# A change to a kernel

A Trainium2 kernel in raw Bass. Each change is traced through the code before it is run; then its result is given, and at the end why.

## The inputs

From the reference program:

~~~python
kernel_name = 'mk_macaron_d1_jaxref_r8_90f93d'
~~~

The reference program's inputs, by name, type and shape:

~~~text
L0_attn_input_sequence: float32 [4, 1024, 128]
L0_attn_Wk: float32 [128, 128]
L0_attn_bk: float32 [128]
L0_attn_gk: float32 [128]
L0_attn_betak: float32 [128]
L0_attn_Wq: float32 [128, 128]
L0_attn_bq: float32 [128]
L0_attn_gq: float32 [128]
L0_attn_betaq: float32 [128]
L0_attn_Wv: float32 [128, 128]
L0_attn_bv: float32 [128]
L0_attn_gv: float32 [128]
L0_attn_betav: float32 [128]
L0_ffn_wqkv: float32 [2, 128, 1536]
L0_ffn_q_scale: float32 [2, 64]
L0_ffn_k_scale: float32 [2, 64]
L0_ffn_wo: float32 [2, 512, 128]
L0_ffn_ln_g: float32 [2, 128]
L0_ffn_ln_b: float32 [2, 128]
L0_ffn_w1: float32 [2, 128, 682]
L0_ffn_b1: float32 [2, 682]
L0_ffn_w2: float32 [2, 341, 128]
L0_ffn_b2: float32 [2, 128]
~~~

## The kernel

This version passes the check below. Parts that the changes do not touch are left out, as marked.

~~~python
from contextlib import ExitStack
import numpy as np
import concourse.bass as bass
from concourse import mybir
ALU = mybir.AluOpType
ACT = mybir.ActivationFunctionType
AX = mybir.AxisListType.X
F32 = mybir.dt.float32
BF16 = mybir.dt.bfloat16
F32R = mybir.dt.float32r
P = 128
DIM = 128
HEADS = 8
DH = 64
WIN = 64
INNER = HEADS * DH
HID = DIM * 4 * 2 // 3
DEPTH = 2
SEQS = 4
SLEN = 1024
TILES = SLEN // P
ITERS = DEPTH * SEQS
NT = ITERS * TILES
PAIRS = HEADS // 2
CH = [(0, 128), (128, 128), (256, HID - 256)]
EPS = 1e-5
QK_SCALE = float(DH) ** 0.5
HALF = TILES // 2
TH, QKV, TQK, ATT, WO, FFN_IN = 1, 2, 4, 5, 6, 7
BURST = TILES + FFN_IN - 1
LAST = (ITERS - 1) * TILES + BURST
KQV, LN_OUT, LN_IN = 0, 3 * TILES, 4 * TILES
SLOTS = 5 * TILES
class Tile:
    def __init__(self, c, stack):
        self.c = c
        self.i = c % TILES
        self.first = stack * NT
    def count(self, back=0, every=1, unit=1):
        return ((self.c - back + self.first) // every + 1) * unit
    def powers(self, skew):
        return self.c + (skew - QKV) + self.first // NT * (NT + FFN_IN - QKV - 1)
    def loads(self):
        return self.c // TILES // SEQS + (self.first // NT * DEPTH + 1)
def need(eng, sem, count):
    if count > 0:
        eng.wait_ge(sem, count)
def pipeline(step, stack, after=None):
    def tile_of(g):
        def f(skew):
            c = g - skew
            return Tile(c, stack) if 0 <= c < NT else None
        return f
    def burst_of(g):
        if (g - BURST) % TILES or g < BURST:
            return None
        return (g - BURST) // TILES + stack * ITERS
    for g in range(LAST + 2):
        step(tile_of(g), burst_of(g), burst_of(g - 1))
        if after:
            after(g)
AHEAD = TILES + 1
DRAIN = NT + QKV
ROWS = SEQS * TILES
def row(g):
    return (g, *divmod(g, TILES)) if 0 <= g < ROWS else None
def prepared(g, j):
    s, r = divmod(g + AHEAD - j, TILES)
    return s if r == 0 and 1 <= s < SEQS else None
def build(nc, x_in, w_attn, b_attn, kq_gain, v_gain, wqkv, qk_gain, wo_in, ln_gb, w1_in, b1_in, w2_in,
          b2_in, rope_in, mask_in, ident_in, out):
    stream = nc.dram_tensor("stream", [DEPTH + 1, SEQS, SLEN + 1, DIM], F32, kind="Internal").ap()
    rope_d = nc.dram_tensor("rope_d", [DEPTH, P, TILES, 2, 2, DH], F32, kind="Internal").ap()
    qkv_d = nc.dram_tensor("qkv_d", [DEPTH, P, 2, 3 * INNER], F32, kind="Internal").ap()
    w1_d = nc.dram_tensor("w1_d", [DEPTH, P, 2, 2 * HID], F32, kind="Internal").ap()
    mid = nc.dram_tensor("mid", [SEQS, SLEN, DIM], F32, kind="Internal").ap()
    with ExitStack() as ctx:
        def sb(name, shape, dt=F32):
            return ctx.enter_context(nc.sbuf_tensor(name, shape, dt))
        def ps(name, cols):
            return ctx.enter_context(nc.psum_tensor(name, [P, cols], F32))
        def sem(name):
            return ctx.enter_context(nc.semaphore(name))
        def sems(name, n):
            return [sem(f"{name}{k}") for k in range(n)]
        ident = sb("ident", [P, P])
# ... lines 87 to 108 left out
        x_att = sb("x_att", [P, TILES, DIM])
        x_mid = sb("x_mid", [P, TILES, DIM])
        x_b2 = sb("x_b2", [P, TILES, DIM])
        x_new = sb("x_new", [P, TILES, DIM])
        h = sb("h", [P, 4, DIM])
        hT = sb("hT", [P, 2, 2, P])
        sq = sb("sq", [P, 2 * INNER])
# ... lines 116 to 131 left out
        pT = sb("pT", [P, HEADS, P])
# ... lines 133 to 141 left out
        v_g = sb("v_g", [P, TILES, DIM])
        x_2 = sb("x_2", [P, TILES, DIM])
        x_2b = sb("x_2b", [P, TILES, DIM])
        pT2 = sb("pT2", [P, TILES, P])
# ... lines 146 to 156 left out
        QK = ps("QK", 1024)
        VB = ps("VB", 512)
        SC = ps("SC", 1024)
        TO = ps("TO", 1536)
        TT, OB = TO[:, 0:1024], TO[:, 1024:1536]
# ... lines 162 to 218 left out
        s_h2T = sem("s_h2T")
        s_h2l = sem("s_h2l")
        s_w1 = sem("s_w1")
        s_gelu = sem("s_gelu")
        s_act2 = sem("s_act2")
        s_w2 = sem("s_w2")
        s_xn = sem("s_xn")
        s_st = sem("s_st")
        g_in = sems("g_in", SEQS)
        g_fin = sems("g_fin", SEQS)
        g_st = sem("g_st")
        g_mv = sem("g_mv")
        g_ve = sem("g_ve")
        g_rs = sem("g_rs")
        g_y = sem("g_y")
        g_sto = sem("g_sto")
        g_ld = sem("g_ld")
        g_x1 = sem("g_x1")
        g_sti = sem("g_sti")
# ... lines 238 to 259 left out
        g_pT = sem("g_pT")
        g_o = sem("g_o")
        g_rl = sem("g_rl")
        g_x2 = sem("g_x2")
        g_sto2 = sem("g_sto2")
        g_mvo = sem("g_mvo")
        g_rso = sem("g_rso")
        g_nbo = sem("g_nbo")
        g_on = sem("g_on")
        g_mid = sems("g_mid", SEQS)
        g_new = sems("g_new", SEQS)
        g_out = sem("g_out")
        block = ctx.enter_context(nc.Block())
        arrived = (x_att, x_mid, x_b2, x_2)
        kept = (v_g, x_2, pT2, pT)
        half_step = (x_att, x_mid, x_b2, sq)
        y_in = gelu[:].rearrange("p a (t c) -> p (a t) c", c=DIM)
        rope_raw = probs[:].rearrange("p b h k -> p (b h k)")
        staged = act2[:].rearrange("p a b c -> p (a b c)")
        w_1raw = staged[:, 0:DEPTH * 2 * HID].rearrange("p (l n) -> p l n", l=DEPTH)
        w_1ln = staged[:, DEPTH * 2 * HID:2 * DEPTH * 2 * HID].rearrange("p (l n) -> p l n", l=DEPTH)
        own_cols, prev_cols = (buf[:].rearrange("p b n -> p (b n)") for buf in (v_own, v_prev))
        third = 3 * INNER
        qkv_raw = [own_cols[:, 0:third], prev_cols[:, 2 * INNER:2 * INNER + third]]
        rope_of = [(rope[:, 0:HALF].rearrange("p t a b d -> p t (a b d)"),
# ... lines 285 to 294 left out
        def x_m(s):
            return x_mid if s else x_2b
        def y_n(s):
            return y_in if s else pT2
        def z_n(s):
            return z if s else z_0
# ... lines 301 to 303 left out
        x_o = (x_2, x_2b)
        def fr(ap):
            return ap.bitcast(F32R)
        def product(mm, dst, left, right):
            for k, (a, b) in enumerate(((0, 0), (0, 1), (1, 0))):
                last = mm(dst, fr(left(a)), fr(right(b)), start=(k == 0), stop=(k == 2))
            return last
        def flat(buf):
            return buf[:].rearrange("p t c -> p (t c)") if len(buf.shape) == 3 else buf[:]
        def tokens(buf):
            return buf[:] if len(buf.shape) == 3 else buf[:].rearrange("p (t c) -> p t c", t=TILES)
        def banks(k):
            src = QK if k % 2 == 0 else TT
            return src[:, 0:512], src[:, 512:1024]
        def summed():
            o = TO[:, 512:1536].rearrange("q (e x) -> q e x", e=2)[:, :, 0:PAIRS * (DH + 1)]
            return o.rearrange("q e (c d) -> q e c d", d=DH + 1)
        def qk(ap):
            return ap.rearrange("p (t h d) -> p t h d", t=2, d=DH)
        def rows(ap):
            return ap.rearrange("(t p) c -> p t c", p=P)
        def stack_done(eng, stack):
            eng.wait_ge(s_st, (stack + 1) * ITERS * 32 + 16)
        @block.sync
        def _(sp):
            for s in range(SEQS):
                sp.dma_start(arrived[s][:], rows(x_in[s])).then_inc(g_in[s], 16)
            for dst, src in ((rope_raw, rope_in.rearrange("p t a b d -> p (t a b d)")), (qkv_raw[0], wqkv[0]),
                             (qkv_raw[1], wqkv[1]), (ident[:], ident_in), (mask_f[:], mask_in),
# ... lines 333 to 342 left out
            sp.wait_ge(s_zero, ZEROED)
            sp.dma_start(stream[:, :, 0, :].rearrange("l s c -> (l s) c"), zeros[0:(DEPTH + 1) * SEQS, :]).then_inc(s_st, 16)
            def store_tables(l):
                for part in range(2):
                    sp.dma_start(rope_d[l, :, part * HALF:part * HALF + HALF].rearrange("p t a b d -> p t (a b d)"),
                                 rope_of[l][part]).then_inc(s_tab, 16)
                    sp.dma_start(qkv_d[l, :, part], qkv_of[l][part]).then_inc(s_tab, 16)
                    sp.dma_start(w1_d[l, :, part], w1_of[l][part]).then_inc(s_tab, 16)
            def load_rope(l, i):
                sp.dma_start(rope[:, i], rope_d[l, :, i]).then_inc(s_rope[i], 16)
            def load_ffn(l, whole=True):
                if whole:
                    sp.dma_start(w_1[:], w1_d[l]).then_inc(s_ffnw, 16)
                sp.dma_start(b_1[:], b_1all[:, l]).then_inc(s_ffnw, 16)
                sp.dma_start(b_2[:], b_2all[:, l]).then_inc(s_ffnw, 16)
                for c, (at, n) in enumerate(CH):
                    sp.dma_start(w_2[0:n, c, :], w2_in[l, at:at + n, :]).then_inc(s_ffnw, 16)
            def load_qk(l):
                sp.dma_start(w_qkv[:, :, 0:1024], qkv_d[l, :, :, 0:1024]).then_inc(s_qkvw, 16)
            def load_v(l):
                sp.dma_start(w_qkv[:, :, 1024:1536], qkv_d[l, :, :, 1024:1536]).then_inc(s_vw, 16)
            def loads(t, l, s):
                i, k = t.i, t.i % 4
                base = P * i
                sp.dma_start(x_att[:, i, :], stream[l, s, base + 1:base + 1 + P, :]).then_inc(s_x[i], 16)
                sp.dma_start(h[:, k, 0:64], stream[l, s, base + 1:base + 1 + P, 0:64]).then_inc(s_h[k], 16)
                sp.dma_start(h[:, k, 64:128], stream[l, s, base:base + P, 64:128]).then_inc(s_h[k], 16)
            def moves(tile):
                if t := tile(QKV):
                    a, k = t.i % 2, t.i
                    need(sp, s_vown, t.count())
                    sp.dma_start(v_prev[0:64, k, :], v_own[0:64, k, :]).then_inc(s_vlo[a], 16)
                    sp.dma_start(v_prev[64:128, (k + 1) % TILES, :], v_own[64:128, k, :]).then_inc(s_vup[a], 16)
                if t := tile(WO):
                    i, k = t.i, t.i % 4
                    need(sp, s_xm, t.count())
                    sp.dma_start(h2[:, k, 0:64], x_mid[:, i, 0:64]).then_inc(s_h2[k], 16)
                    sp.dma_start(h2[1:128, k, 64:128], x_mid[0:127, i, 64:128]).then_inc(s_h2[k], 16)
                    before = x_mid[127:128, i - 1, 64:128] if i else zeros[0:1, 0:64]
                    sp.dma_start(h2[0:1, k, 64:128], before).then_inc(s_h2[k], 16)
            def store(l, s, n):
                for half in range(2):
                    need(sp, s_xn, n * 2 + (half + 1))
                    a, b = half * HALF, (half + 1) * HALF
                    sp.dma_start(rows(stream[l + 1, s, 1 + a * P:1 + b * P, :]), x_new[:, a:b, :]).then_inc(s_st, 16)
            def stack(k):
                first = k * ITERS
                def iteration(n, at=(), after_burst=None):
                    l, s = divmod(n, SEQS)
                    for j in range(TILES):
                        def tile(skew):
                            c = n * TILES + j - skew
                            return Tile(c, k) if 0 <= c < NT else None
                        if j == 0 and l > 0:
                            need(sp, s_st, (first - 1 + n) * 32 + 16)
                        if j == 0 and l == 0 and k == 1:
                            sp.wait_ge(g_new[s], 16)
                        loads(tile(0), l, s)
                        for when, do in at:
                            if when == j:
                                do()
                        moves(tile)
                        if j == BURST - TILES and n:
                            lb, sb_ = divmod(n - 1, SEQS)
                            store(lb, sb_, n - 1 + first)
                            if after_burst:
                                after_burst()
                def wait_tile(s_, n, unit=1):
                    need(sp, s_, (n + k * NT + 1) * unit)
                if k == 0:
                    sp.dma_start(w_o[:], wo_in.rearrange("l (c p) n -> p l c n", p=P)).then_inc(s_wow, 16)
                    for s in range(SEQS):
                        sp.wait_ge(g_y, s + 1)
                        sp.dma_start(rows(stream[0, s, 1:, :]), arrived[s][:]).then_inc(g_sto, 16)
                    sp.wait_ge(s_lo, 4)
                    store_tables(1)
                    sp.wait_ge(s_w, N_CONST)
                    sp.wait_ge(s_b1, 1)
                    load_ffn(0, whole=False)
                    sp.wait_ge(g_sto, 16 * SEQS)
                    sp.wait_ge(s_st, 16)
                def last_of_attention():
                    attention_stores(SEQS - 1)
                    sp.wait_ge(g_o, ROWS)
                    for s in range(SEQS - 1):
                        sp.wait_ge(g_mid[s], 16)
                        sp.dma_start(tokens(kept[s]), rows(mid[s])).then_inc(g_fin[s], 16)
                iteration(0, [(3, last_of_attention)] if k else ())
                if k == 0:
                    sp.wait_ge(s_rope[TILES - 1], 1)
                    sp.wait_ge(s_qkvw, 1)
                    sp.wait_ge(s_ffnw, 96 - 15)
                    store_tables(0)
                for n in range(1, SEQS - 1):
                    iteration(n)
                sp.wait_ge(s_tab, DEPTH * 6 * 16)
                m = (SEQS - 1) * TILES
                def rope_after(i):
                    def do():
                        wait_tile(s_rot, m + i)
                        load_rope(1, i)
                    return do
                iteration(SEQS - 1, [(i + 3, rope_after(i)) for i in range(TILES - 3)])
                def after_qk():
                    wait_tile(s_k, m + TILES - 1)
                    load_qk(1)
                def after_v():
                    wait_tile(s_v, m + TILES - 1)
                    load_v(1)
# ... lines 452 to 455 left out
                def half_step_loads():
                    sp.dma_start(x_2b[:], rows(x_in[0])).then_inc(g_ld, 16)
                    sp.dma_start(v_g[:], rows(stream[DEPTH, 0, 1:, :])).then_inc(g_ld, 16)
                iteration(ITERS - 1, () if k else [(0, half_step_loads)])
                for g in range(NT, LAST + 1):
                    moves(lambda skew: Tile(g - skew, k) if 0 <= g - skew < NT else None)
                if k == 0:
                    sp.dma_start(x_att[:], rows(x_in[1])).then_inc(g_ld, 16)
                    sp.wait_ge(s_o, NT)
                    sp.dma_start(x_h1, rows(stream[DEPTH, 1, 1:, :])).then_inc(g_ld, 16)
                store(1, SEQS - 1, first + ITERS - 1)
            stack(0)
            stack_done(sp, 0)
            def attention_loads(s):
                sp.wait_ge(g_x1, s)
                sp.dma_start(x_att[:], rows(x_in[s])).then_inc(g_ld, 16)
                sp.dma_start(x_b2[:], rows(stream[DEPTH, s, 1:, :])).then_inc(g_ld, 16)
            def attention_stores(s):
                sp.wait_ge(g_x2, (s + 1) * TILES)
                sp.dma_start(rows(mid[s]), x_o[s % 2][:]).then_inc(g_mid[s], 16)
                sp.wait_ge(g_on, s + 1)
                sp.dma_start(rows(stream[0, s, 1:, :]), x_new[:]).then_inc(g_new[s], 16)
            load_qk(0)
            load_v(0)
            for i in range(TILES):
                load_rope(0, i)
            load_ffn(0)
            for s in range(2, SEQS):
                attention_loads(s)
            for s in range(SEQS - 1):
                attention_stores(s)
            sp.wait_ge(g_x1, SEQS)
            stack(1)
            stack_done(sp, 1)
            sp.dma_start(tokens(kept[SEQS - 1]), rows(mid[SEQS - 1])).then_inc(g_fin[SEQS - 1], 16)
            for s in range(SEQS):
                sp.dma_start(tokens(half_step[s]), rows(stream[DEPTH, s, 1:, :])).then_inc(g_fin[s], 16)
            for s in range(SEQS):
                sp.wait_ge(g_x2, ROWS + s + 1)
                sp.dma_start(rows(out[s]), tokens(kept[s])).then_inc(g_out, 16)
            sp.wait_ge(g_out, SEQS * 16)
        @block.tensor
        def _(pe):
            mm = nc.tensor.matmul
            def transpose(dst, src):
                return nc.tensor.transpose(dst, src, ident[:])
            pe.wait_ge(s_w, N_CONST)
            pe.wait_ge(s_cast, 2)
            for l in range(DEPTH):
                for g in range(2):
# ... lines 506 to 511 left out
            def probs_transposed(t, half):
                pe.wait_ge(s_p, t.count(unit=2) + (half - 1))
                for hd in range(4 * half, 4 * half + 4):
                    last = transpose(TT[:, hd * P:hd * P + P], probs[:, t.i % 2, hd, :])
                last.then_inc(s_tp, 1)
            def masked(t, bank):
                m = 1 if t.i == 0 else 0
                mm(SC[:, bank * 512:bank * 512 + 512], ident_b[:],
                   mask_b[:, m:m + 1, :].to_broadcast([P, 4, P]), start=True, stop=False,
                   skip_group_check=True)
# ... lines 522 to 537 left out
            def step(stack):
                def f(tile, burst, before):
                    if t := tile(TQK):
                        b = t.i % 2
# ... lines 542 to 555 left out
                    if t := tile(QKV):
# ... lines 557 to 562 left out
                        if before is not None:
                            pe.wait_ge(s_xn, before * 2 + 1)
                        if t.i == 0:
                            need(pe, s_vw, (t.loads() - 1) * 16)
# ... lines 567 to 583 left out
                    if t := tile(ATT):
                        if before is not None:
                            pe.wait_ge(s_xn, before * 2 + 2)
                        probs_transposed(t, 0)
                    if t := tile(ATT):
# ... lines 589 to 646 left out
                def w2_half(half):
                    dst = VB if half == 0 else TT
                    pe.wait_ge(s_act2, n * 6 + (3 * half + 3))
                    if half == 0:
                        if t := tile(TH):
                            pe.wait_ge(s_hl, t.count())
                    for q in range(HALF):
                        for c, (at, m) in enumerate(CH):
                            last = mm(dst[:, q * DIM:q * DIM + DIM], act2[0:m, half, c, q * P:q * P + P],
                                      w_2[0:m, c, :], start=(c == 0), stop=(c == 2))
                    last.then_inc(s_w2, 1)
# ... lines 658 to 661 left out
            def projected(s, i):
                if i == 0:
                    pe.wait_ge(g_yT, s * 2 + 2)
                else:
                    pe.wait_ge(g_z, s * TILES + i)
                mm(VB[:, 0:384], y_T[:, i * P:i * P + P],
                   w_kqv[:, :, :].rearrange("p a b -> p (a b)"), start=True, stop=True).then_inc(g_pr, 1)
            def y_turned(s, half):
                if half == 0:
                    pe.wait_ge(g_yn, s + 1)
                    need(pe, g_kT, s * 4)
                else:
                    pe.wait_ge(g_yT, s * 2 + 1)
                for i in range(HALF):
                    last = transpose(VB[:, i * P:i * P + P], y_in[:, half * HALF + i, :])
                last.then_inc(g_ty, 1)
            def z_turned(s, m, half):
                n = 2 * m + half
                if half == 0:
                    pe.wait_ge(g_zn, s * 2 + (m + 1))
                if n:
                    pe.wait_ge(g_kT, s * 4 + n)
                else:
                    pe.wait_ge(g_z, s * TILES + TILES)
                for i in range(HALF):
                    last = transpose(VB[:, i * P:i * P + P], z[:, half * HALF + i, m * DIM:m * DIM + DIM])
                last.then_inc(g_tk, 1)
# ... lines 689 to 715 left out
            for g in range(-1, ROWS + 2):
# ... lines 717 to 769 left out
                if (s := prepared(g, 7)) is not None:
                    z_turned(s, 1, 0)
            pe.wait_ge(g_x2, ROWS)
            pipeline(step(1), 1)
        @block.vector
        def _(dve):
# ... lines 776 to 782 left out
            def stats(tile, slot):
                return v.bn_stats(st_g[:, slot, :], tile)
            def stats_fence(signal, n):
                dve.wait_ge(signal, n * 2 - 1)
                v.tensor_copy(fence[:], zeros[:, 0:1]).then_inc(signal, 1)
            def aggregate(slot):
                for k in range(slot, slot + TILES):
                    last = v.bn_aggr(mv_g[:, k, :], st_g[:, k, :])
                return last
            def normalise(dst, src, slot):
                for k in range(TILES):
                    m = slot + k
                    last = v.tensor_scalar(dst[:, k, :], src[:, k, :], mv_g[:, m, 0:1], rs_g[:, m:m + 1],
                                           ALU.subtract, ALU.mult)
                return last
# ... lines 798 to 811 left out
            def rotation(l, i, n):
                at = i % HALF
                return v.tensor_tensor(rope_of[l][i // HALF][:, at:at + n], rope_raw.rearrange("p (t m) -> p t m", t=TILES)[:, i:i + n],
                                       gains[:, l].rearrange("p a b d -> p (a b d)").unsqueeze(1).to_broadcast([P, n, 4 * DH]),
                                       ALU.mult)
            for l in (1, 0):
                if l:
                    for i in (0, HALF):
                        rotation(l, i, HALF).then_inc(s_lo, 1)
                else:
                    for i in range(TILES):
# ... lines 823 to 837 left out
            def shifted_in(s, i):
# ... lines 839 to 849 left out
                else:
                    src = (QK if i % 4 >= 2 else SC)[:, i % 2 * 512:i % 2 * 512 + 512]
                v.tensor_tensor(z_n(s)[:, i, :], src[:, 0:384], b_kqv[:], ALU.add).then_inc(g_z, 1)
            def z_stats(s, i):
                dve.wait_ge(g_z, s * TILES + (i + 1))
                for m in range(3):
                    last = stats(z_n(s)[:, i, m * DIM:m * DIM + DIM], KQV + m * TILES + i)
                if i == TILES - 1:
                    last.then_inc(g_stk, 1)
            def z_moments(s):
                stats_fence(g_stk, s + 1)
                need(dve, g_rsk, s * 4)
                need(dve, g_nbv, s)
                for m in range(3):
                    aggregate(KQV + m * TILES).then_inc(g_mvk, 1)
            def z_normalised(s, m):
                dve.wait_ge(g_rsk, s * 4 + (2 * m + 2))
                zz = z_n(s)[:, :, m * DIM:m * DIM + DIM]
                normalise(zz, zz, KQV + m * TILES).then_inc(g_zn, 1)
            def y_normalised(s):
                dve.wait_ge(g_rsi, s * 2 + 2)
                if s >= 2:
                    dve.wait_ge(g_ty, s * 2)
                    dve.wait_ge(g_xy, s)
                normalise(y_n(s), x_m(s), LN_IN).then_inc(g_yn, 1)
            def joined(s):
                dve.wait_ge(g_ld, s * 32 + 32)
                need(dve, g_xy, s)
                v.scalar_tensor_tensor(out=flat(x_m(s)), in0=(flat(v_g), x_h1.rearrange("p t c -> p (t c)"), flat(x_b2), flat(x_b2))[s], scalar=0.5, in1=flat(x_att if s else x_2b),
                                       op0=ALU.mult, op1=ALU.add).then_inc(g_x1, 1)
            def joined_stats(s, tiles):
                dve.wait_ge(g_x1, s + 1)
                for k in tiles:
                    last = stats(x_m(s)[:, k, :], LN_IN + k)
                return last
            def joined_moments(s, last):
                last.then_inc(g_sti, 1)
                stats_fence(g_sti, s + 1)
                need(dve, g_rsi, s * 2)
                aggregate(LN_IN).then_inc(g_mvi, 1)
            def input_stage(s):
                joined(s)
                joined_moments(s, joined_stats(s, range(TILES)))
# ... lines 893 to 909 left out
            def highest(t, half):
                dve.wait_ge(s_s, t.count())
                v.tensor_reduce(top[:, t.i % 2, 4 * half:4 * half + 4],
                                SC[:, half * 512:half * 512 + 512].rearrange("q (h k) -> q h k", h=4),
                                AX, ALU.max).then_inc(s_mx, 1)
            def shifted(t, half):
                hd = slice(4 * half, 4 * half + 4)
                dve.wait_ge(s_mx, t.count(unit=2) + (half - 1))
                v.scalar_tensor_tensor(out=shift[:, t.i % 2, hd], in0=top[:, t.i % 2, hd], scalar=-1.0,
                                       in1=inverse[:, t.i % 4, 0:8].rearrange("p (c e) -> p e c", e=2)[:, half], op0=ALU.mult, op1=ALU.mult).then_inc(s_sh, 1)
            def squares_summed(t):
                b = t.i % 2
                dve.wait_ge(s_sq, t.count())
                v.tensor_reduce(norm2[:, b, :], sq[:].rearrange("p (h d) -> p h d", d=DH), AX, ALU.add).then_inc(s_n2, 1)
            def clipped(t):
                k = t.i % 4
                dve.wait_ge(s_n2, t.count())
                if t.c >= 4:
                    dve.wait_ge(s_pw, Tile(t.c - 4, t.first // NT).powers(QKV + 1))
                v.tensor_scalar(squares[:, k, 0:16], norm2[:, t.i % 2, :], 1e-24, None, ALU.max).then_inc(s_cl, 1)
            def rotated(t, m, signal):
                i = t.i
                dve.wait_ge(signal, t.count())
                src = qk(QK[:, :])[:, m]
                v.tensor_tensor(qk(rope_c[:])[:, m], src,
                                rope[:, i, m, 0:1, :].to_broadcast([P, HEADS, DH]), ALU.mult)
                sin = rope[:, i, m, 1:2, :].rearrange("p o (a d) -> p o a d", a=2)
                last = v.tensor_tensor(qk(rope_s[:])[:, m].rearrange("p h (a d) -> p h a d", a=2),
                                       src.rearrange("p h (a d) -> p h a d", a=2)[:, :, ::-1, :],
                                       sin.to_broadcast([P, HEADS, 2, 32]), ALU.mult)
                return last
            def step(tile, burst, before):
                if before is not None:
                    for half in range(2):
                        dve.wait_ge(s_w2, before * 2 + (half + 1))
                        if half == 0:
                            if before == ITERS:
                                dve.wait_ge(g_new[SEQS - 1], 16)
                            dve.wait_ge(s_xb2, tile(FFN_IN + 1).count())
                            dve.wait_ge(s_st, before * 32 + 16)
                        src = (VB[:] if half == 0 else TT[:, 0:512]).rearrange("p (t c) -> p t c", t=HALF)
                        v.tensor_tensor(x_new[:, half * HALF:half * HALF + HALF, :], src,
                                        x_b2[:, half * HALF:half * HALF + HALF, :], ALU.add).then_inc(s_xn, 1)
                if t := tile(FFN_IN):
                    b, k = t.i % 2, t.i % 4
                    dve.wait_ge(s_h2[k], t.count(every=4, unit=48))
                    v.bn_stats(st2[:, b, :], h2[:, k, :]).then_inc(s_st2, 1)
                if t := tile(QKV + 1):
                    clipped(t)
                if t := tile(FFN_IN):
                    dve.wait_ge(s_st2, t.count())
                    v.bn_aggr(mv2[:, t.i % 2, :], st2[:, t.i % 2, :]).then_inc(s_mv2, 1)
                    dve.wait_ge(s_mv2, t.count())
                    v.tensor_scalar(squares[:, t.i % 4, 16:17], mv2[:, t.i % 2, 1:2], EPS, None, ALU.add).then_inc(s_ve2, 1)
                if t := tile(QKV):
                    dve.wait_ge(s_rope[t.i], t.loads() * 16 - 15)
# ... lines 966 to 968 left out
                if t := tile(WO):
# ... lines 970 to 972 left out
                    need(dve, s_xb2, t.count(back=2))
                    v.tensor_tensor(x_mid[:, i, :], OB[:, 0:DIM], x_att[:, i, :], ALU.add).then_inc(s_xm, 1)
                if t := tile(QKV):
                    rotated(t, 1, s_k).then_inc(s_rot, 1)
                if t := tile(FFN_IN):
# ... lines 978 to 980 left out
                    v.tensor_scalar(h2n[:, b, :], h2[:, k, :], mv2[:, b, 0:1], inverse[:, k, 16:17],
                                    ALU.subtract, ALU.mult).then_inc(s_h2n, 1)
                if t := tile(TQK):
                    need(dve, s_p, t.count(back=2, unit=2))
# ... lines 985 to 987 left out
                if t := tile(ATT):
# ... lines 989 to 993 left out
                    v.tensor_tensor(o_n[:].rearrange("q (c e d) -> q e c d", c=PAIRS, e=2), summed()[:, :, :, 0:DH],
                                    rsums[:, b, :].rearrange("q (e c) -> q e c", e=2).unsqueeze(3).to_broadcast([P, 2, PAIRS, DH]),
                                    ALU.mult).then_inc(s_on, 1)
                if t := tile(TH):
                    b = t.i % 2
# ... lines 999 to 1016 left out
                if burst is not None:
                    n = burst
                    for k in range(6):
                        if k == 2 and (t := tile(QKV)):
                            squares_summed(t)
                        if n == ITERS - 1:
                            z_stats(0, k + 1)
                        half, c = divmod(k, 3)
                        m = CH[c][1]
                        dve.wait_ge(s_gelu, n * 6 + (k + 1))
                        dve.wait_ge(s_w1, n * 12 + (2 * k + 2))
                        v.scalar_tensor_tensor(out=act2[0:m, half, c, :], in0=banks(k)[0][0:m], scalar=b_1[0:m, c:c + 1],
                                               in1=gelu[0:m, k % 2, :], op0=ALU.add, op1=ALU.mult).then_inc(s_act2, 1)
            dve.wait_ge(s_tab, 6 * 16)
            dve.wait_ge(s_qkvw, 1)
            v.memset(v_own[:, :, :].rearrange("p t (h d) -> p (t h) d", d=DH + 1)[:, :, DH:DH + 1], 1.0).then_inc(s_vone, 1)
            pipeline(step, 0, after)
            for g in range(-1, ROWS + 3):
                if g == 4:
                    dve.wait_ge(g_tk, 4)
                    dve.wait_ge(g_vg, 1)
                    v.memset(v_own[:, :, :].rearrange("p t (h d) -> p (t h) d", d=DH + 1)[:, :, DH:DH + 1], 1.0).then_inc(s_vone, 1)
                if (s := prepared(g, 3)) is not None:
# ... lines 1040 to 1078 left out
                if t := row(g - 2):
# ... lines 1080 to 1085 left out
                    v.scalar_tensor_tensor(out=x_o[s % 2][:, i, :], in0=OB[:, 0:DIM], scalar=rl_g[:, b:b + 1],
                                           in1=x_o[s % 2][:, i, :], op0=ALU.mult, op1=ALU.add).then_inc(g_x2, 1)
                    dve.wait_ge(g_x2, k + 1)
                    last = stats(x_o[s % 2][:, i, :], LN_OUT + i)
                    if i == TILES - 1:
                        last.then_inc(g_sto2, 1)
                        stats_fence(g_sto2, s + 1)
                        need(dve, g_nbo, s)
                        aggregate(LN_OUT).then_inc(g_mvo, 1)
                if (s := prepared(g, 6)) is not None:
                    z_normalised(s, 1)
            pipeline(step, 1)
            for s in range(SEQS):
                dve.wait_ge(g_fin[s], 32)
                v.scalar_tensor_tensor(out=flat(kept[s]), in0=flat(half_step[s]), scalar=0.5, in1=flat(kept[s]),
                                       op0=ALU.mult, op1=ALU.add).then_inc(g_x2, 1)
        @block.scalar
        def _(act):
            def copy(dst, src):
                return nc.scalar.activation(dst, src, ACT.Copy)
            def exponentials(t, half):
                b = t.i % 2
                act.wait_ge(s_sh, t.count(unit=2) + (half - 1))
                for hd in range(4 * half, 4 * half + 4):
                    last = nc.scalar.activation(probs[:, b, hd, :], SC[:, hd * P:hd * P + P], ACT.Exp,
                                                bias=shift[:, b, hd:hd + 1], scale=inverse[:, t.i % 4, hd % 4 * 2 + half:hd % 4 * 2 + half + 1])
                last.then_inc(s_p, 1)
            def step(tile, burst, before):
                if t := tile(TQK):
                    b = t.i % 2
                    act.wait_ge(s_tqk, t.count(unit=2) - 1)
                    need(act, s_s, t.count(back=1))
                    copy(kT[:, :, 2 * b:2 * b + 2, :].rearrange("d c s k -> d c (s k)"),
                         QK[:, 512:1024].rearrange("d (c t) -> d c t", c=PAIRS)).then_inc(s_kT, 1)
                    act.wait_ge(s_tqk, t.count(unit=2))
                    copy(qT[:, b], QK[:, 0:512].rearrange("d (c t) -> d c t", c=PAIRS)).then_inc(s_qT, 1)
                if t := tile(WO):
                    act.wait_ge(s_to, t.count())
                    need(act, s_y, t.count(back=1))
                    copy(oT[:], OB[:].rearrange("d (c t) -> d c t", c=PAIRS)).then_inc(s_oT, 1)
                if before is None and (t := tile(ATT)):
                    need(act, s_tp, t.count(back=2, unit=2))
                    exponentials(t, 0)
                    exponentials(t, 1)
                if t := tile(QKV):
                    b = t.i % 2
                    act.wait_ge(s_v, t.count())
                    need(act, s_o, t.count(back=TILES - 1))
                    if t.c >= 2:
                        act.wait_ge(s_vlo[b], t.count(back=2, every=2, unit=16))
                        act.wait_ge(s_vup[b], t.count(back=2, every=2, unit=16))
                    copy(v_own[:, t.i, :].rearrange("p (h d) -> p h d", h=HEADS)[:, :, 0:DH],
                         VB[:].rearrange("p (h d) -> p h d", h=HEADS)).then_inc(s_vown, 1)
                if t := tile(ATT):
                    need(act, s_o, t.count(back=1))
                    act.wait_ge(s_tp, t.count(unit=2))
                    copy(pT[:], TT[:].rearrange("k (h q) -> k h q", h=HEADS)).then_inc(s_pTa, 1)
                if t := tile(QKV):
                    need(act, s_n2, t.count(back=1))
                    act.wait_ge(s_rot, t.count())
                    nc.scalar.activation(sq[:], QK[:], ACT.Square).then_inc(s_sq, 1)
                if t := tile(TH):
                    act.wait_ge(s_th, t.count())
                    if t2 := tile(FFN_IN):
                        act.wait_ge(s_th2, t2.count())
                    need(act, s_v, t.count(back=2))
                    copy(fr(hT[:, t.i % 2, 0, :]), VB[:, 0:P]).then_inc(s_hT, 1)
                if t := tile(FFN_IN):
                    act.wait_ge(s_th2, t.count())
                    copy(fr(h2T[:, 0, t.i * P:t.i * P + P]), VB[:, P:2 * P]).then_inc(s_h2T, 1)
                if burst is not None:
                    n = burst
                    for k in range(6):
                        c = k % 3
                        m = CH[c][1]
                        act.wait_ge(s_w1, n * 12 + (2 * k + 1))
                        if k >= 2:
                            act.wait_ge(s_act2, n * 6 + (k - 1))
                        nc.scalar.activation(gelu[0:m, k % 2, :], banks(k)[1][0:m], ACT.Gelu,
                                             bias=b_1[0:m, 3 + c:4 + c]).then_inc(s_gelu, 1)
                    if t := tile(TQK):
                        need(act, s_tp, t.count(back=2, unit=2))
                        exponentials(t, 0)
                        exponentials(t, 1)
# ... lines 1170 to 1177 left out
            def normalise(dst, src, slot):
                for k in range(TILES):
                    n = slot + k
                    last = nc.scalar.activation(dst[:, k, :], src[:, k, :], ACT.Identity,
                                                bias=nb_g[:, n:n + 1], scale=rs_g[:, n:n + 1])
                return last
            def y_moved(s, half):
                act.wait_ge(g_ty, s * 2 + (half + 1))
                if half == 0:
                    need(act, g_pr, s * TILES)
                src = VB[:] if s else SC[:, half * 512:half * 512 + 512]
                copy(y_T[:, half * 512:half * 512 + 512], src).then_inc(g_yT, 1)
            def z_moved(s, m, half):
                act.wait_ge(g_tk, s * 4 + (2 * m + half + 1))
                src = VB[:] if s else (QK if m else SC)[:, half * 512:half * 512 + 512]
                nc.scalar.activation((q_T if m else k_T)[s % 2][:, half * 512:half * 512 + 512], src, ACT.Identity,
                                     bias=kq_gb[:, 2 * m + 1:2 * m + 2], scale=kq_gb[:, 2 * m:2 * m + 1]).then_inc(g_kT, 1)
            def v_normalised(s):
                act.wait_ge(g_nbv, s + 1)
                zz = z_n(s)[:, :, 2 * DIM:3 * DIM]
                normalise(zz, zz, KQV + 2 * TILES).then_inc(g_vn, 1)
            def out_normalised(s):
                act.wait_ge(g_nbo, s + 1)
                if s:
                    act.wait_ge(g_new[s - 1], 16)
                else:
                    stack_done(act, 0)
                normalise(x_new, x_o[s % 2], LN_OUT).then_inc(g_on, 1)
            def after(g):
                if g == DRAIN + 2:
                    y_moved(0, 0)
                    y_moved(0, 1)
                if g == DRAIN + 5:
                    for m in range(2):
                        z_moved(0, m, 0)
                        z_moved(0, m, 1)
                    v_normalised(0)
            pipeline(step, 0, after)
            for g in range(-1, ROWS + 1):
# ... lines 1217 to 1234 left out
                if t := row(g - 1):
# ... lines 1236 to 1238 left out
                    if k == 1:
                        act.wait_ge(g_xy, 1)
                    copy((pT2 if k % 2 else pT)[:], TT[:].rearrange("k (h q) -> k h q", h=TILES)).then_inc(g_pT, 1)
                if (s := prepared(g, 7)) is not None:
                    v_normalised(s)
                if (t := row(g - 5)) and t[2] == TILES - 1:
                    out_normalised(t[1])
            def after_attention(g):
                if g == 3:
                    out_normalised(SEQS - 1)
# ... lines 1249 to 1251 left out
        def _(pool):
            g = nc.gpsimd
            pool.wait_ge(s_zero, ZEROED)
            def rstd(slot, lot):
                own = slice(slot, slot + TILES)
                pool.wait_ge(g_mv, lot)
                g.tensor_tensor(ve_g[:, own], mv_g[:, own, 1], epsilon[:, 0:TILES], ALU.add).then_inc(g_ve, 1)
                pool.wait_ge(g_ve, lot)
                g.tensor_tensor(rs_g[:, own], ve_g[:, own], mhalf[:, 0:TILES], ALU.pow).then_inc(g_rs, 1)
# ... lines 1261 to 1265 left out
            last.then_inc(s_fold, 1)
            def step(tile, burst, before):
                t, t2 = tile(QKV + 1), tile(FFN_IN)
                if t:
                    pool.wait_ge(s_cl, t.count())
                    need(pool, s_p, t.count(back=4, unit=2))
                if t2:
                    pool.wait_ge(s_ve2, t2.count())
                if t or t2:
                    k, cols = (t or t2).i % 4, slice(0 if t else 16, 17 if t2 else 16)
                    g.tensor_tensor(inverse[:, k, cols], squares[:, k, cols], mhalf[:, cols], ALU.pow).then_inc(s_pw, 1)
                if t := tile(QKV + 1):
                    pool.wait_ge(s_pw, t.powers(QKV + 1))
                    pool.wait_ge(s_ka, t.count())
                    need(pool, s_tqk, t.count(back=2, unit=2))
                    g.tensor_tensor(k_r[:, t.i % 2, :].rearrange("p (h d) -> p h d", h=HEADS),
                                    k_a[:].rearrange("p (h d) -> p h d", h=HEADS),
                                    inverse[:, t.i % 4, 8:16].unsqueeze(2).to_broadcast([P, HEADS, DH]), ALU.mult).then_inc(s_kr, 1)
                if t := tile(FFN_IN):
                    i = t.i
                    if i == 0:
                        pool.wait_ge(s_ffnw, t.loads() * 96 - 15)
                        n = t.count(back=TILES, every=TILES, unit=2)
                        need(pool, s_xn, n)
                    pool.wait_ge(s_xm, t.count())
                    g.tensor_tensor(x_b2[:, i, :], x_mid[:, i, :], b_2[:], ALU.add).then_inc(s_xb2, 1)
                if t := tile(QKV):
                    b = t.i % 2
                    pool.wait_ge(s_rot, t.count())
                    need(pool, s_tqk, t.count(back=2, unit=2))
                    g.tensor_tensor(q_r[:, b, :], rope_c[:, 0:512], rope_s[:, 0:512], ALU.add).then_inc(s_qr, 1)
                    need(pool, s_kr, t.count(back=1))
                    g.tensor_tensor(k_a[:], rope_c[:, 512:1024], rope_s[:, 512:1024], ALU.add).then_inc(s_ka, 1)
            def rstd_of(slot, n, moments, lot, inverse):
                own = slice(slot, slot + TILES)
                pool.wait_ge(moments, n)
                g.tensor_tensor(ve_g[:, own], mv_g[:, own, 1], epsilon[:, 0:TILES], ALU.add).then_inc(inverse, 1)
                pool.wait_ge(inverse, 2 * lot - 1)
                g.tensor_tensor(rs_g[:, own], ve_g[:, own], mhalf[:, 0:TILES], ALU.pow).then_inc(inverse, 1)
            def rstd_and_shift(slot, n, moments, lot, inverse, shift):
                own = slice(slot, slot + TILES)
                pool.wait_ge(moments, n)
                g_ = nc.gpsimd
                g_.tensor_tensor(ve_g[:, own], mv_g[:, own, 1], epsilon[:, 0:TILES], ALU.add)
                g_.tensor_tensor(mn_g[:, own], mv_g[:, own, 0], minus[:], ALU.mult).then_inc(inverse, 1)
                pool.wait_ge(inverse, 2 * lot - 1)
                g_.tensor_tensor(rs_g[:, own], ve_g[:, own], mhalf[:, 0:TILES], ALU.pow).then_inc(inverse, 1)
                pool.wait_ge(inverse, 2 * lot)
                g_.tensor_tensor(nb_g[:, own], mn_g[:, own], rs_g[:, own], ALU.mult).then_inc(shift, 1)
            def kqv_rstd(s):
                need(pool, g_zn, s * 2)
                need(pool, g_vn, s)
                for m in range(2):
                    rstd_of(KQV + m * TILES, s * 3 + m + 1, g_mvk, s * 2 + m + 1, g_rsk)
                rstd_and_shift(KQV + 2 * TILES, s * 3 + 3, g_mvk, s + 1, g_rsv, g_nbv)
            def residual(s):
                if s >= 2:
                    pool.wait_ge(g_on, s - 1)
                    pool.wait_ge(g_mid[s - 2], 16)
                g.tensor_tensor(flat(x_o[s % 2]), flat(x_m(s)), y_n(s).rearrange("p t c -> p (t c)") if s else flat(pT2), ALU.add).then_inc(g_xy, 1)
            def values(s):
                pool.wait_ge(g_vn, s + 1)
                if s >= 2:
                    pool.wait_ge(g_o, (s - 1) * TILES)
                vz = z_n(s)[:, :, 2 * DIM:3 * DIM]
                scaled = k_r[:].rearrange("p a (t c) -> p (a t) c", c=DIM)
                g.tensor_tensor(scaled, vz, v_gb[:, 0:1, :].to_broadcast([P, TILES, DIM]), ALU.mult).then_inc(g_vg, 1)
                pool.wait_ge(g_vg, s * 2 + 1)
                g.tensor_tensor(v_n[s % 2], scaled, v_gb[:, 1:2, :].to_broadcast([P, TILES, DIM]), ALU.add).then_inc(g_vg, 1)
            def after(g):
                if g == DRAIN + 1:
                    rstd_of(LN_IN, 1, g_mvi, 1, g_rsi)
                if g == DRAIN + 2:
                    pool.wait_ge(g_yn, 1)
                    residual(0)
                if g == DRAIN + 4:
                    kqv_rstd(0)
# ... lines 1343 to 1360 left out
ZEROED = 6
N_CONST = 16 * 16
# ... lines 1363 to 1387 left out
    return (np.ascontiguousarray(rope), np.ascontiguousarray(mask), np.eye(P, dtype=f))
def kernel(**inputs):
# ... lines 1390 to 1392 left out
    A, L = "L0_attn_", "L0_ffn_"
# ... lines 1394 to 1412 left out
    args = [nc.dram_tensor(k, v.shape, mybir.dt.from_np(v.dtype), kind="ExternalInput").ap() for k, v in arrays.items()]
    out = nc.dram_tensor("out", [SEQS, SLEN, DIM], F32, kind="ExternalOutput").ap()
# ... lines 1415 to 1418 left out
~~~

## The check

Each version is built for the chip and then run in the instruction-level simulator with its race detector on. The run must end, and the outputs must be finite and agree with the reference within bounds. A version can fail by a data race, a semaphore race, a deadlock, NaN or inf, wrong values, a read of memory that it has not written, or a refusal by the build. The simulator fills memory that was never written with NaN and refuses most reads of bytes that still belong to an earlier tile. The race detector takes semaphore waits and drains, with what follows from them, as order. Queue order serves between TensorE's matmuls and transposes, except in the row-tile case below; on another engine it does not order a compute instruction's write after an earlier compute instruction's read, whatever the distance. It also counts as data races, when nothing orders them, two engines on one PSUM bank and 32-partition quadrant, reads included; two matmuls from different row tiles of one tiling mode into one bank and quadrant; and two Pool instructions in which different Q7 cores both read or both write the same 16 partitions, the cores being counted from each operand's start partition. A wait on an engine's compute instruction covers its earlier compute instructions. Most reads of SBUF or PSUM bytes last written under another tensor's name are refused, padding included.

## Change 1, to the kernel above

~~~diff
--- before.py
+++ after.py
@@ -73,7 +73,7 @@
     rope_d = nc.dram_tensor("rope_d", [DEPTH, P, TILES, 2, 2, DH], F32, kind="Internal").ap()
     qkv_d = nc.dram_tensor("qkv_d", [DEPTH, P, 2, 3 * INNER], F32, kind="Internal").ap()
     w1_d = nc.dram_tensor("w1_d", [DEPTH, P, 2, 2 * HID], F32, kind="Internal").ap()
-    mid = nc.dram_tensor("mid", [SEQS, SLEN, DIM], F32, kind="Internal").ap()
+    mid = nc.dram_tensor("mid", [2, SLEN, DIM], F32, kind="Internal").ap()
     with ExitStack() as ctx:
         def sb(name, shape, dt=F32):
             return ctx.enter_context(nc.sbuf_tensor(name, shape, dt))
@@ -225,7 +225,7 @@
         s_xn = sem("s_xn")
         s_st = sem("s_st")
         g_in = sems("g_in", SEQS)
-        g_fin = sems("g_fin", SEQS)
+        g_fin = sems("g_fin", 2)
         g_st = sem("g_st")
         g_mv = sem("g_mv")
         g_ve = sem("g_ve")
@@ -266,13 +266,12 @@
         g_rso = sem("g_rso")
         g_nbo = sem("g_nbo")
         g_on = sem("g_on")
-        g_mid = sems("g_mid", SEQS)
+        g_mid = sems("g_mid", 2)
         g_new = sems("g_new", SEQS)
         g_out = sem("g_out")
         block = ctx.enter_context(nc.Block())
         arrived = (x_att, x_mid, x_b2, x_2)
-        kept = (v_g, x_2, pT2, pT)
-        half_step = (x_att, x_mid, x_b2, sq)
+        kept = (v_g, pT2, x_2, x_2b)
         y_in = gelu[:].rearrange("p a (t c) -> p (a t) c", c=DIM)
         rope_raw = probs[:].rearrange("p b h k -> p (b h k)")
         staged = act2[:].rearrange("p a b c -> p (a b c)")
@@ -385,6 +384,9 @@
                     need(sp, s_xn, n * 2 + (half + 1))
                     a, b = half * HALF, (half + 1) * HALF
                     sp.dma_start(rows(stream[l + 1, s, 1 + a * P:1 + b * P, :]), x_new[:, a:b, :]).then_inc(s_st, 16)
+            def result(s):
+                sp.wait_ge(g_x2, ROWS + s + 1)
+                sp.dma_start(rows(out[s]), tokens(kept[s])).then_inc(g_out, 16)
             def stack(k):
                 first = k * ITERS
                 def iteration(n, at=(), after_burst=None):
@@ -394,7 +396,7 @@
                             c = n * TILES + j - skew
                             return Tile(c, k) if 0 <= c < NT else None
                         if j == 0 and l > 0:
-                            need(sp, s_st, (first - 1 + n) * 32 + 16)
+                            need(sp, s_st, (first - 1 + (min(n, SEQS + 1) if k else n)) * 32 + 16)
                         if j == 0 and l == 0 and k == 1:
                             sp.wait_ge(g_new[s], 16)
                         loads(tile(0), l, s)
@@ -404,7 +406,10 @@
                         moves(tile)
                         if j == BURST - TILES and n:
                             lb, sb_ = divmod(n - 1, SEQS)
-                            store(lb, sb_, n - 1 + first)
+                            if k == 0 or lb == 0:
+                                store(lb, sb_, n - 1 + first)
+                            elif sb_ > 0:
+                                result(sb_ - 1)
                             if after_burst:
                                 after_burst()
                 def wait_tile(s_, n, unit=1):
@@ -424,7 +429,7 @@
                 def last_of_attention():
                     attention_stores(SEQS - 1)
                     sp.wait_ge(g_o, ROWS)
-                    for s in range(SEQS - 1):
+                    for s in range(2):
                         sp.wait_ge(g_mid[s], 16)
                         sp.dma_start(tokens(kept[s]), rows(mid[s])).then_inc(g_fin[s], 16)
                 iteration(0, [(3, last_of_attention)] if k else ())
@@ -463,7 +468,7 @@
                     sp.dma_start(x_att[:], rows(x_in[1])).then_inc(g_ld, 16)
                     sp.wait_ge(s_o, NT)
                     sp.dma_start(x_h1, rows(stream[DEPTH, 1, 1:, :])).then_inc(g_ld, 16)
-                store(1, SEQS - 1, first + ITERS - 1)
+                    store(1, SEQS - 1, first + ITERS - 1)
             stack(0)
             stack_done(sp, 0)
             def attention_loads(s):
@@ -472,7 +477,8 @@
                 sp.dma_start(x_b2[:], rows(stream[DEPTH, s, 1:, :])).then_inc(g_ld, 16)
             def attention_stores(s):
                 sp.wait_ge(g_x2, (s + 1) * TILES)
-                sp.dma_start(rows(mid[s]), x_o[s % 2][:]).then_inc(g_mid[s], 16)
+                if s < 2:
+                    sp.dma_start(rows(mid[s]), x_o[s % 2][:]).then_inc(g_mid[s], 16)
                 sp.wait_ge(g_on, s + 1)
                 sp.dma_start(rows(stream[0, s, 1:, :]), x_new[:]).then_inc(g_new[s], 16)
             load_qk(0)
@@ -486,14 +492,12 @@
                 attention_stores(s)
             sp.wait_ge(g_x1, SEQS)
             stack(1)
-            stack_done(sp, 1)
-            sp.dma_start(tokens(kept[SEQS - 1]), rows(mid[SEQS - 1])).then_inc(g_fin[SEQS - 1], 16)
-            for s in range(SEQS):
-                sp.dma_start(tokens(half_step[s]), rows(stream[DEPTH, s, 1:, :])).then_inc(g_fin[s], 16)
-            for s in range(SEQS):
-                sp.wait_ge(g_x2, ROWS + s + 1)
-                sp.dma_start(rows(out[s]), tokens(kept[s])).then_inc(g_out, 16)
-            sp.wait_ge(g_out, SEQS * 16)
+            result(SEQS - 2)
+            for half in range(2):
+                sp.wait_ge(g_x2, ROWS + SEQS + half)
+                a, b = half * HALF, (half + 1) * HALF
+                sp.dma_start(rows(out[SEQS - 1, a * P:b * P, :]), tokens(kept[SEQS - 1])[:, a:b, :]).then_inc(g_out, 16)
+            sp.wait_ge(g_out, (SEQS + 1) * 16)
         @block.tensor
         def _(pe):
             mm = nc.tensor.matmul
@@ -938,6 +942,9 @@
                                        src.rearrange("p h (a d) -> p h a d", a=2)[:, :, ::-1, :],
                                        sin.to_broadcast([P, HEADS, 2, 32]), ALU.mult)
                 return last
+            def finished(s, t):
+                v.scalar_tensor_tensor(out=tokens(kept[s])[:, t, :], in0=x_new[:, t, :], scalar=0.5,
+                                       in1=tokens(kept[s])[:, t, :], op0=ALU.mult, op1=ALU.add).then_inc(g_x2, 1)
             def step(tile, burst, before):
                 if before is not None:
                     for half in range(2):
@@ -946,10 +953,15 @@
                             if before == ITERS:
                                 dve.wait_ge(g_new[SEQS - 1], 16)
                             dve.wait_ge(s_xb2, tile(FFN_IN + 1).count())
-                            dve.wait_ge(s_st, before * 32 + 16)
+                            if before > ITERS + SEQS:
+                                dve.wait_ge(g_x2, ROWS + before - ITERS - SEQS)
+                            dve.wait_ge(s_st, min(before, ITERS + SEQS) * 32 + 16)
                         src = (VB[:] if half == 0 else TT[:, 0:512]).rearrange("p (t c) -> p t c", t=HALF)
                         v.tensor_tensor(x_new[:, half * HALF:half * HALF + HALF, :], src,
                                         x_b2[:, half * HALF:half * HALF + HALF, :], ALU.add).then_inc(s_xn, 1)
+                        if before == 2 * ITERS - 1:
+                            dve.wait_ge(s_xn, before * 2 + (half + 1))
+                            finished(SEQS - 1, slice(half * HALF, half * HALF + HALF))
                 if t := tile(FFN_IN):
                     b, k = t.i % 2, t.i % 4
                     dve.wait_ge(s_h2[k], t.count(every=4, unit=48))
@@ -1027,6 +1039,11 @@
                         dve.wait_ge(s_w1, n * 12 + (2 * k + 2))
                         v.scalar_tensor_tensor(out=act2[0:m, half, c, :], in0=banks(k)[0][0:m], scalar=b_1[0:m, c:c + 1],
                                                in1=gelu[0:m, k % 2, :], op0=ALU.add, op1=ALU.mult).then_inc(s_act2, 1)
+                    if (s := n - ITERS - SEQS - 1) >= 0:
+                        if s < 2:
+                            dve.wait_ge(g_fin[s], 16)
+                        dve.wait_ge(s_xn, n * 2)
+                        finished(s, slice(0, TILES))
             dve.wait_ge(s_tab, 6 * 16)
             dve.wait_ge(s_qkvw, 1)
             v.memset(v_own[:, :, :].rearrange("p t (h d) -> p (t h) d", d=DH + 1)[:, :, DH:DH + 1], 1.0).then_inc(s_vone, 1)
@@ -1095,10 +1112,6 @@
                 if (s := prepared(g, 6)) is not None:
                     z_normalised(s, 1)
             pipeline(step, 1)
-            for s in range(SEQS):
-                dve.wait_ge(g_fin[s], 32)
-                v.scalar_tensor_tensor(out=flat(kept[s]), in0=flat(half_step[s]), scalar=0.5, in1=flat(kept[s]),
-                                       op0=ALU.mult, op1=ALU.add).then_inc(g_x2, 1)
         @block.scalar
         def _(act):
             def copy(dst, src):
~~~

### Trace

**Step 1. Hunks.**
1. `mid` shrinks to `[2, SLEN, DIM]`.
2. `g_fin` shrinks to 2 semaphores.
3. `g_mid` shrinks to 2, `kept = (v_g, pT2, x_2, x_2b)`, and `half_step` goes.
4. New `result(s)`: waits `g_x2`, moves `kept[s]` to `out[s]`, raises `g_out`.
5. The `s_st` wait of `iteration` is capped in stack 1.
6. Stack 1, layer 1 calls `result(sb_ - 1)` in place of `store`.
7. `last_of_attention` reloads s = 0, 1 only.
8. The last `store` runs for `k == 0` only.
9. `attention_stores` writes `mid` for s < 2 only.
10. The SP tail becomes `result(2)` plus two half DMAs, with `g_out` at 80.
11. New VectorE `finished`, writing `kept[s]` from `x_new`.
12. `step` gains a `g_x2` wait, a capped `s_st` wait and two `finished` halves.
13. The burst gains one `finished`.
14. The final VectorE loop goes.

Constants: ITERS = 8, NT = 64, BURST = 14, LAST = 70, ROWS = 32. In stack 1, burst n runs at g = 14 + 8(n − 8), and `before` = n one step later. Parts of `stack`, `step` and `after` are left out.

**Step 2. Do the shorter lists cover every index?** `residual` waits `g_mid[s - 2]` for s = 2, 3, which gives indices 0 and 1. `attention_stores` and `last_of_attention` use `mid[s]`, `g_mid[s]` and `g_fin[s]` for s < 2. The burst waits `g_fin[s]` under `if s < 2`. Every printed index is in range.

**Step 3. Can every `s_st` wait still be reached?** Stack 0 gives 16 + 8·32 = 272, which is the value in `stack_done(eng, 0)`. Stack 1 stores at iterations n = 1..4, where `lb == 0`, so the totals are 304, 336, 368 and 400.
- SP at n = 4 waits (7 + 4)·32 + 16 = 368, all that has been issued by then. It includes `stream[1, 0]`.
- SP at n = 5, 6, 7 waits (7 + 5)·32 + 16 = 400. It includes `stream[1, 1..3]`.
- VectorE waits `min(before, 12) * 32 + 16`: 272 at 8, 368 at 11, 400 at 12..15.

The store of burst `before` waits on `s_xn`, which VectorE raises only after its own `s_st` wait. No later DMA can therefore fill the count early. The Trainium skill, "DMA: Bandwidth & Descriptors", warns that DMAs in flight on one semaphore can do so; here each wait equals the full issued total.

**Step 4. Does `finished` read the right `x_new`, after it is written?**
- Burst 13 (g = 54): s = 0, waits `s_xn` ≥ 26. Both halves of `before` = 12 bring the count to 26, and iteration 12 is layer 1, sequence 0. `g_x2` becomes 33.
- Burst 14 (g = 62): s = 1, `s_xn` ≥ 28, `g_x2` 34.
- Burst 15 (g = 70): s = 2, `s_xn` ≥ 30, `g_x2` 35.
- `before` = 15 (g = 71, inside `range(LAST + 2)`): waits 31 and then 32, each after its own half's add. `g_x2` becomes 36 and 37.

The formula 0.5·`x_new` + `kept` equals the removed one, because `half_step[s]` was `x_new` after a trip through `stream[DEPTH]`.

**Step 5. Is `x_new` overwritten while `finished` still reads it?** Both run on VectorE, where queue order does not order a write after a read. `dve.wait_ge(g_x2, ROWS + before - ITERS - SEQS)` gives 33, 34 and 35 for `before` = 13, 14, 15, which are exactly the three whole-buffer `finished` calls. At `before` = 15 the first `finished` reads tiles 0:4 and the following add writes tiles 4:8, so the two are disjoint. At `before` = 12 the last reader is store 11, covered by 400.

**Step 6. Who writes `v_g` and `pT2` before `finished`?** The DMA from `mid[s]` does, after `sp.wait_ge(g_mid[s], 16)` and `sp.wait_ge(g_o, ROWS)`. The `g_o` wait puts the load behind the attention phase that consumes ScalarE's copies into `pT2`. Each `g_fin[s]` now has one DMA, and VectorE waits for 16. `mid[1]` comes from `x_o[1]`, matching `kept[1]` and `out[1]`.

**Step 7. Do `x_2` and `x_2b` still hold sequences 2 and 3, and are earlier readers done?** `x_o[s % 2]` leaves s = 2 in `x_2` and s = 3 in `x_2b`. The reload into `x_2` is gone, and `half_step_loads` writes `x_2b` only for k = 0. Earlier accesses are ordered as follows.
- VectorE's `stats` reads are behind `stats_fence(g_sto2, s + 1)`.
- ScalarE's `out_normalised` reads and raises `g_on`. SP waits `g_on` ≥ 4 before the `g_new[3]` DMA, and VectorE waits `g_new[SEQS - 1]` at `before == ITERS`.
- The `mid` DMAs out of `x_2` and `x_2b` are behind Pool's `g_mid` waits, ahead of the rewrite for s = 2, 3.

The chain through `g_new[3]` closes the write in `finished` against ScalarE's read.

**Step 8. Can SP block on `result`?** `result(0)` sits at iteration 6, j = 6 (g = 54), after that step's `loads` and `moves`, and waits 33. VectorE raises 33 at the end of its step 54, which needs `s_h2` for tile 47 (issued at step 53) and loads up to tile 53. All are issued earlier. `result(1)` at g = 62 waits 34 in the same way. Iteration 5 has `sb_` = 0 and issues nothing. After the stack, `result(2)` waits 35 and the halves wait 36 and 37. `g_out` collects three results and two halves, 5·16 = 80, equal to `(SEQS + 1) * 16`. The calls for iterations 4 to 6 are in left-out lines 452 to 455.

**Step 9. Which waits go with the removed blocks?** The dropped stores carried `s_xn` waits on SP, and the tail carried `stack_done(sp, 1)` and `g_fin` ≥ 32.
- The tail's waits guarded loads into `pT`, `sq`, `x_att`, `x_mid` and `x_b2`, and those loads are gone too.
- SP's per-tile writes keep their own guards. The load of tile 47 into `x_att[:, 7]` follows `need(sp, s_xm, …)` for tile 40, past tile 39's read. `h2` and `v_prev` follow `s_xm` and `s_vown` inside `moves`.
- The last layer-0 burst (11) is stored at iteration 4, where `lb == 0`, so that `s_xn` wait stays in front of `after_burst()`. The `after_burst` argument itself is left out.

**Step 10. Are the new operands legal?** `finished` uses fp32 SBUF tiles, all starting at partition 0, with an immediate scalar. The two inputs start in the same quadrant, as the Trainium skill, "VectorE: DVE Perf Modes", requires. All four `kept` buffers are 3-D, so `tokens` returns `buf[:]`, shape [128, 8, 128]. Each slice is one contiguous run of 1024 or 512 elements per partition. The Trainium skill does not say how many free dims `scalar_tensor_tensor` takes, so a small build risk remains. SBUF and PSUM allocations are unchanged, and four semaphores fewer are used.

**Step 11. Weighing.** No printed line gives a race, an unreachable count or a changed value. The riskiest new access is the overwrite of `x_new` after `finished` reads it, closed by `dve.wait_ge(g_x2, ROWS + before - ITERS - SEQS)`. Next is the write into `x_2b`, closed through `g_new[SEQS - 1]`. What remains is the left-out code and the 3-D operand form. The version is expected to pass.

Verdict before the run: it passes the check (chance of passing: 87 in 100).

### Result

The version passed the check. It also gave the right result on a Trainium2 chip.

## Why change 1 passed

A near version failed with a data race:

~~~text
RaceCondition: Single-core race (core 0)
WRITE(x_new) without proper synchronization with prior op READ(x_new) which is DVE instruction #2987, but this WRITE is only synchronized with DVE instructions through #2984.
Prior Instruction I-22447 : DVE TensorScalarPtr wait:S[s_xn]>=26 out=[dt.float32@v_g_set:[[1024, 128], [1, 1024]]] in=[dt.float32@x_new_set:[[1024, 128], [1, 1024]], 0.5, dt.float32@v_g_set:[[1024, 128], [1, 1024]]] op0=AluOpType.mult reverse0=False op1=AluOpType.add reverse1=False apply_transpose=False is_tensor_scalar_addr=False is_scalar_tensor_tensor=True is_tensor_tensor_scan=False negate_second_output=False  update:S[g_x2]++1
[cut]
~~~

From that version to this one:

~~~diff
--- before.py
+++ after.py
@@ -954,4 +954,6 @@
                                 dve.wait_ge(g_new[SEQS - 1], 16)
                             dve.wait_ge(s_xb2, tile(FFN_IN + 1).count())
+                            if before > ITERS + SEQS:
+                                dve.wait_ge(g_x2, ROWS + before - ITERS - SEQS)
                             dve.wait_ge(s_st, min(before, ITERS + SEQS) * 32 + 16)
                         src = (VB[:] if half == 0 else TT[:, 0:512]).rearrange("p (t c) -> p t c", t=HALF)
~~~

The most exposed place is `x_new`. The change makes VectorE read it in `finished`, and one step later the `before` block of `step` writes it again with `v.tensor_tensor(x_new[:, half * HALF:half * HALF + HALF, :], src, ...)`. Before the change, `dve.wait_ge(s_st, before * 32 + 16)` held that write behind the store DMA, the only printed reader between two such writes of a stack. Layer 1 of stack 1 is no longer stored and the wait is capped at 400, so it covers nothing new from `before` = 13 on.

The rule comes from the check's description: off TensorE, queue order does not order a compute instruction's write after an earlier compute instruction's read, whatever the distance.

The near version lacked `dve.wait_ge(g_x2, ROWS + before - ITERS - SEQS)`. Its message names the reader as I-22447, waiting `s_xn` ≥ 26, reading `x_new`, writing `v_g` and raising `g_x2`. That is `finished(0, ...)` in burst 13, since 13·2 = 26 and `kept[0]` is `v_g`. The writer is cut from the message; the next printed write to `x_new` after that read is the half-0 add at `before` = 13. The read is DVE instruction #2987, and the write was synchronised only through #2984.

The added wait gives 32 + 13 − 12 = 33, the count that this `finished` raises, then 34 and 35 for bursts 14 and 15. The near version on a chip: not run.

The trace in hindsight. Step 5 decided it: it named the `x_new` overwrite after `finished` and closed it with the `g_x2` wait at 33, 34 and 35, the line the near version lacked. Step 8 rested on left-out lines for the calls of iterations 4 to 6, step 9 on the unprinted `after_burst` argument, and steps 6 and 7 partly on left-out parts of the attention loop. The pass settles these, and settles step 10's doubt about the 3-D operand: the build accepted it, and the near version's message shows it lowered to `[[1024, 128], [1, 1024]]`.

To carry over. When a store DMA is replaced by a VectorE read of the same buffer, check that the next VectorE write to the bytes it reads is behind a wait that covers the new reader, or behind an explicit drain, because the old wait on the DMA's semaphore no longer covers the read.
